# A change to a kernel

A Trainium2 kernel in raw Bass. Each change is traced through the code before it is run; then its result is given, and at the end why.

## The inputs

From the reference program:

~~~python
kernel_name = 'mk_metaformer_d2_conv_nchw256_r4_a414dd'
~~~

The reference program's inputs, by name, type and shape:

~~~text
x: float32 [8, 64, 16, 16]
L0_conv_w_off: float32 [27, 64, 3, 3]
L0_conv_b_off: float32 [27]
L0_conv_w: float32 [64, 64, 3, 3]
L0_conv_b: float32 [64]
L0_conv_gamma: float32 [64]
L0_conv_beta: float32 [64]
L0_conv_run_mean: float32 [64]
L0_conv_run_var: float32 [64]
L0_ffn_U_i: float32 [64, 64]
L0_ffn_V_i: float32 [64, 64]
L0_ffn_b_i: float32 [64]
L0_ffn_U_f: float32 [64, 64]
L0_ffn_V_f: float32 [64, 64]
L0_ffn_b_f: float32 [64]
L0_ffn_U_c: float32 [64, 64]
L0_ffn_V_c: float32 [64, 64]
L0_ffn_b_c: float32 [64]
L0_ffn_U_o: float32 [64, 64]
L0_ffn_V_o: float32 [64, 64]
L0_ffn_b_o: float32 [64]
L1_conv_offset_w: float32 [27, 64, 3, 3]
L1_conv_offset_b: float32 [27]
L1_conv_dcn_w: float32 [64, 64, 3, 3]
L1_ffn_router_w: float32 [8, 64]
L1_ffn_w1: float32 [8, 682, 64]
L1_ffn_w2: float32 [8, 64, 682]
L1_ffn_w3: float32 [8, 682, 64]
~~~

## The kernel

This version passes the check below.

~~~python
from contextlib import ExitStack
import concourse.bass as bass
from concourse import mybir
F32 = mybir.dt.float32
BF16 = mybir.dt.bfloat16
ALU = mybir.AluOpType
ACT = mybir.ActivationFunctionType
AX = mybir.AxisListType
B, C, H, W = 8, 64, 16, 16
T = H * W
BQ = B // 2
COLS = BQ * T
P = 2 * C
TAPS = 9
OFF = 3 * TAPS
PW = W + 2
PADN = PW * PW
NP = 6
KG = 3
MATS = 2 * TAPS * 2
TG = 4
NG = MATS // TG
LAG = 2
RING = 3
SLOTS = 2 * W
E = 8
HID = 682
HT = -(-HID // 128)
HP = HT * 128
NCH = 4
CH = B * T // NCH
JJ = CH // 128
def build(nc, x, consts, conv_w, conv_b, sample_w, bn, lstm_u, lstm_v, lstm_b, router, w13, w2, out):
    with ExitStack() as ctx:
        def sb(name, shape, dt=F32):
            return ctx.enter_context(nc.sbuf_tensor(name, shape, dt))
        def sem(name):
            return ctx.enter_context(nc.semaphore(name))
        bank = [ctx.enter_context(nc.psum_tensor(f"bank{i}", [P, 512], F32)) for i in range(8)]
        tent_c = sb("tent_c", [P, 2, 2, TAPS, 16])
        ident = sb("ident", [P, P])
        mean_w = sb("mean_w", [P, P])
        rank_c = sb("rank_c", [P, E])
        xs = sb("xs", [P, COLS])
        xn = sb("xn", [P, COLS + T])
        xc = sb("xc", [P, COLS])
        sq = sb("sq", [P, COLS])
        pad = [sb(f"pad{p}", [P, PADN]) for p in range(2)]
        convw = [sb(f"convw{l}", [P, 2, NP, OFF]) for l in range(2)]
        convb = sb("convb", [OFF, 2])
        samw = [sb(f"samw{l}", [P, 2, TAPS * C]) for l in range(2)]
        bnp = sb("bnp", [P, 6])
        bnw = sb("bnw", [P, 6])
        om = sb("om", [OFF, T])
        omt = [sb(f"omt{p}", [P, 2, OFF]) for p in range(2)]
        sig = [sb(f"sig{p}", [P, 2, TAPS]) for p in range(2)]
        dist = sb("dist", [P, 2, 2 * TAPS, 16])
        ndist = sb("ndist", [P, 2, 2 * TAPS, 16])
        tent = [sb(f"tent{p}", [P, 2, 2 * TAPS, 16]) for p in range(2)]
        tentx = [sb(f"tentx{p}", [P, 2, TAPS, 16]) for p in range(2)]
        st = [sb(f"st{p}", [P, 2, TAPS, 256]) for p in range(2)]
        smat = sb("smat", [P, RING, TG, 128])
        zw = [sb(f"zw{p}", [P, 2, TAPS * C]) for p in range(2)]
        osb = sb("osb", [P, 2, 2, C])
        ores = sb("ores", [P, T])
        lu = sb("lu", [P, 2, 192])
        lv = sb("lv", [C, 192])
        lb = sb("lb", [1, 192])
        ones = sb("ones", [1, 128])
        hr = sb("hr", [C, SLOTS, B])
        cand = sb("cand", [C, B, 2])
        og = sb("og", [C, B])
        hup = sb("hup", [P, 2, BQ, W])
        rw = sb("rw", [P, 2 * E])
        stage = sb("stage", [P, 2, 2 * HP])
        resid = sb("resid", [P, 2 * HP])
        wa = sb("wa", [P, E, 2 * HP], BF16)
        wb = sb("wb", [P, E, 2 * HP], BF16)
        wc = sb("wc", [P, E, 2 * HP], BF16)
        w2s = sb("w2s", [P, E, HT, C])
        def over(t, at, shape, dt=F32):
            n = 1
            for s in shape[1:]:
                n *= s
            flat = t.rearrange("p a b c -> p (a b c)")
            if dt == BF16:
                return flat[:, at:at + n // 2].bitcast(BF16)
            return flat[:, at:at + n]
        epsc = sb("epsc", [P, 2])
        st0, st1 = st[0][:, :, :, :], st[1][:, :, :, :]
        r12 = over(st0, 0, [P, 2 * COLS], BF16)
        r13 = over(st0, 1024, [P, 2 * COLS], BF16)
        x1 = over(st0, 2048, [P, COLS], BF16)
        x2 = over(st0, 2560, [P, COLS], BF16)
        x3 = over(st0, 3072, [P, COLS], BF16)
        acc = over(st1, 0, [P, 1024]).rearrange("p (j h c) -> p j h c", j=8, h=2)
        silu = over(st1, 1024, [P, 1024]).rearrange("p (u n) -> p u n", u=2)
        hid = over(st1, 2048, [P, 1536]).rearrange("p (u n) -> p u n", u=3)
        gt = over(st1, 3584, [P, 1024]).rearrange("p (k g e) -> p k g e", k=8, e=E)
        spare = smat[:, :, :, :].rearrange("p a b c -> p (a b c)")
        small = spare[:, 0:128].rearrange("p (k g) -> p k g", k=8)
        g1 = spare[:, 128:256].rearrange("p (j h e) -> p j h e", j=8, h=2)
        ge = spare[:, 256:272].rearrange("p (j h) -> p j h", j=8)
        S = {}
        def s(name):
            if name not in S:
                S[name] = sem(name)
            return S[name]
        for l in range(2):
            for n in ("pad_main", "pad_shift", "conv_done", "om_sb", "omt_ps", "omt_sb", "z_ps", "z_act",
                      "z_dve", "sig", "tent", "st_ready", "tr_done", "tr_copied", "sz_done",
                      "dist", "ndist", "tents", "osb", "out_ps", "out_sb", "res"):
                s(f"c{l}_{n}")
        for l in range(4):
            for n in ("mean", "xc", "sq", "var", "sd", "rs", "xn"):
                s(f"n{l}_{n}")
        for n in ("ld_const", "ld_x", "ld_conv", "ld_lstm", "ld_w2", "zero", "bn_a", "bn_d", "g_a", "g_b", "split_up", "tick", "tick_d", "g_c", "m_ge", "m_sm", "stage_in0", "stage_in1",
                  "split", "split_done", "l_x", "l_gi", "l_o", "l_act", "l_oact", "l_c", "l_tc", "l_h", "l_hc",
                  "l_up", "l_res", "l_init", "m_parts", "m_rep", "m_log", "m_max", "m_exp", "m_g", "m_acc0",
                  "m_h", "m_silu", "m_hid", "m_y", "m_acc", "m_tr", "m_out", "st_out"):
            s(n)
        def pixels(t, p0, p1, b4):
            return t[p0:p1, bass.ts(b4, T)]
        block = ctx.enter_context(nc.Block())
        @block.sync
        def _(sp):
            sp.dma_start(xs[0:C, :].rearrange("c (b t) -> c b t", b=BQ), x[0]).then_inc(s("ld_x"), 16)
            sp.dma_start(xs[C:P, :].rearrange("c (b t) -> c b t", b=BQ), x[1]).then_inc(s("ld_x"), 16)
            sp.dma_start(mean_w[:, :], consts[:, 0:P]).then_inc(s("ld_const"), 16)
            sp.dma_start(ident[:, :], consts[:, P:2 * P]).then_inc(s("ld_const"), 16)
            sp.dma_start(rank_c[:, :], consts[:, 2 * P:2 * P + E]).then_inc(s("ld_const"), 16)
            sp.dma_start(tent_c[:, :, :, :, :].rearrange("p a b c d -> p (a b c d)"),
                         consts[:, 2 * P + E:]).then_inc(s("ld_const"), 16)
            def load_expert(e, q):
                for hf in range(2):
                    sp.dma_start(stage[hf * C:hf * C + C, q, :], w13[e]).then_inc(s(f"stage_in{q}"), 16)
            load_expert(0, 0)
            load_expert(1, 1)
            with sp.Fori(1, E // 2) as i:
                for q in range(2):
                    sp.wait_ge(s("split"), 2 * i + q - 1)
                    load_expert(2 * i + q, q)
            for q in range(2):
                sp.wait_ge(s("m_out"), q + 1)
                for hf in range(2):
                    sp.dma_start(out[hf][:, 2 * q:2 * q + 2, :],
                                 xs[hf * C:hf * C + C, q * 512:q * 512 + 512]
                                 .rearrange("c (b t) -> c b t", b=2)).then_inc(s("st_out"), 16)
            sp.wait_ge(s("st_out"), 64)
        @block.tensor
        def _(pe):
            def norm(l, ready):
                for wait_sem, v in ready:
                    pe.wait_ge(s(wait_sem), v)
                for j in range(2):
                    nc.tensor.matmul(bank[j][:, :], mean_w[:, :], xs[:, j * 512:j * 512 + 512],
                                     start=True, stop=True).then_inc(s(f"n{l}_mean"), 1)
                for j in range(2):
                    pe.wait_ge(s(f"n{l}_sq"), j + 1)
                    nc.tensor.matmul(bank[2 + j][:, :], mean_w[:, :], sq[:, j * 512:j * 512 + 512],
                                     start=True, stop=True).then_inc(s(f"n{l}_var"), 1)
            def conv(l):
                c = f"c{l}_"
                pe.sem_inc(s(c + "tr_done"), 1 + NG)
                pe.sem_inc(s(c + "sz_done"), 1)
                pe.sem_inc(s(c + "out_ps"), 1)
                def offsets(m, p):
                    pe.wait_ge(s(c + "pad_main"), 2 * m + 2)
                    pe.wait_ge(s(c + "pad_shift"), m + 1)
                    pe.wait_ge(s(c + "omt_sb"), m)
                    img = pad[p][:, :].rearrange("p (y x) -> p y x", x=PW)
                    for j in range(NP):
                        ky, kx = j // 2, 2 * (j % 2)
                        mm = nc.tensor.matmul(bank[0][0:OFF, 0:T], convw[l][:, p, j, :],
                                              img[:, ky:ky + H, kx:kx + W], start=(j == 0), stop=(j == NP - 1))
                    mm.then_inc(s(c + "conv_done"), 1)
                    def taps(half):
                        pe.wait_ge(s(c + "z_act"), 2 * m + half)
                        pe.wait_ge(s(c + "z_dve"), 2 * m + half)
                        src = sq[:, p * T + half * 128:p * T + half * 128 + 128]
                        for j in range(2):
                            mm = nc.tensor.matmul(bank[1 + j][:, 0:288], src,
                                                  samw[l][:, p, j * 288:j * 288 + 288], start=True, stop=True)
                            mm.then_inc(s(c + "z_ps"), 1)
                    taps(0)
                    pe.wait_ge(s("ld_const"), 64)
                    pe.wait_ge(s(c + "om_sb"), m + 1)
                    for t in range(2):
                        mm = nc.tensor.transpose(bank[0][:, 256 + t * OFF:256 + (t + 1) * OFF],
                                                 om[:, t * 128:t * 128 + 128], ident[0:OFF, 0:OFF])
                    mm.then_inc(s(c + "omt_ps"), 1)
                    taps(1)
                def sample(m, p):
                    for g in range(NG + LAG):
                        if g < NG:
                            last = TG * g + TG - 1
                            pe.wait_ge(s(c + "st_ready"), 1 + 6 * m + last // (2 * KG) + 1)
                            if g >= RING:
                                pe.wait_ge(s(c + "tr_copied"), 1 + NG * m + g - RING + 1)
                            else:
                                pe.wait_ge(s(c + "tr_copied"), 1 + NG * m)
                            for k in range(TG):
                                t, tap, half = (TG * g + k) // 18, (TG * g + k) % 18 // 2, k % 2
                                mm = nc.tensor.transpose(bank[3 + g % RING][:, k * 128:k * 128 + 128],
                                                         st[p][:, t, tap, half * 128:half * 128 + 128], ident[:, :])
                            mm.then_inc(s(c + "tr_done"), 1)
                        if g >= LAG:
                            h = g - LAG
                            pe.wait_ge(s(c + "tr_copied"), 1 + NG * m + h + 1)
                            if h == 0:
                                pe.wait_ge(s(c + "z_act"), 2 * m + 2)
                                pe.wait_ge(s(c + "z_dve"), 2 * m + 2)
                            for k in range(TG):
                                a = TG * h + k
                                t, tap, half = a // 18, a % 18 // 2, k % 2
                                mm = nc.tensor.matmul(bank[6][:, (2 * p + t) * C:(2 * p + t + 1) * C],
                                                      smat[:, h % RING, k, :],
                                                      zw[p][:, half, tap * C:tap * C + C],
                                                      start=(p == 0 and a == 0), stop=(a % 18 == 17),
                                                      skip_group_check=True)
                            mm.then_inc(s(c + "sz_done"), 1)
                def turn(i):
                    pe.wait_ge(s(c + "osb"), i + 1)
                    pe.wait_ge(s(c + "out_sb"), 1 + i)
                    for t in range(2):
                        mm = nc.tensor.transpose(bank[7][:, t * 128:t * 128 + 128],
                                                 osb[:, t, :, :].rearrange("p h c -> p (h c)"), ident[:, :])
                    mm.then_inc(s(c + "out_ps"), 1)
                def pair(i, last):
                    offsets(2 * i + 1, 1)
                    sample(2 * i, 0)
                    if not last:
                        offsets(2 * i + 2, 0)
                    sample(2 * i + 1, 1)
                    turn(i)
                offsets(0, 0)
                with pe.Fori(0, BQ - 1) as i:
                    pair(i, False)
                pair(BQ - 1, True)
            pe.wait_ge(s("ld_const"), 64)
            norm(0, [("ld_x", 32)])
            pe.wait_ge(s("ld_conv"), 16 * 5)
            pe.wait_ge(s("n0_xn"), 2)
            conv(0)
            norm(1, [("c0_res", 1 + BQ)])
            pe.wait_ge(s("ld_lstm"), 16 * 3)
            pe.wait_ge(s("n1_xn"), 2)
            pe.wait_ge(s("l_init"), 4)
            def gates_x(r, q):
                for (bk, lo, m) in ((bank[q], 0, 128), (bank[2 + q], 128, C)):
                    nc.tensor.matmul(bk[0:m, 0:128], lb[:, lo:lo + m], ones[:, :],
                                     start=True, stop=False, skip_group_check=True)
                    for hf in range(2):
                        rhs = xn[:, bass.ds(r * W, COLS)].rearrange("p (b t) -> p b t", b=BQ)[:, :, 0:W]
                        nc.tensor.matmul(bk[0:m, hf * C:hf * C + C], lu[:, hf, lo:lo + m], rhs,
                                         start=False, stop=False, skip_group_check=True)
            gates_x(0, 0)
            with pe.Fori(0, H // 2) as i:
                for q in range(2):
                    for t in range(W):
                        slot = q * W + t
                        pe.wait_ge(s("l_h"), SLOTS * i + slot + 1)
                        prev = hr[:, (slot - 1) % SLOTS, :]
                        gi = bank[q][:, 0:128].rearrange("p (b t) -> p t b", t=W)[:, t, :]
                        go = bank[2 + q][0:C, 0:128].rearrange("p (b t) -> p t b", t=W)[:, t, :]
                        nc.tensor.matmul(gi, lv[:, 0:128], prev, start=False, stop=True,
                                         skip_group_check=True).then_inc(s("l_gi"), 1)
                        nc.tensor.matmul(go, lv[:, 128:192], prev, start=False, stop=True,
                                         skip_group_check=True).then_inc(s("l_o"), 1)
                        if t == 4:
                            gates_x(2 * i + q + 1, 1 - q)
            pe.wait_ge(s("ld_w2"), 48)
            norm(2, [("l_res", H + 2)])
            pe.wait_ge(s("n2_xn"), 2)
            conv(1)
            norm(3, [("c1_res", 1 + BQ)])
            pe.wait_ge(s("n3_xn"), 2)
            for j in range(8):
                mm = nc.tensor.matmul(bank[6][:, j * 16:j * 16 + 16], xn[:, j * 128:j * 128 + 128], rw[:, :],
                                      start=(j == 0), stop=True, skip_group_check=True)
            mm.then_inc(s("m_log"), 1)
            pe.wait_ge(s("m_rep"), 8)
            pe.wait_ge(s("split_done"), 1 + E)
            pe.wait_ge(s("split_up"), E)
            pe.wait_ge(s("ld_w2"), 48)
            U = NCH * HT
            with pe.Fori(0, E) as e:
                for u in range(U + 1):
                    if u < U:
                        ch, t = u // HT, u % HT
                        tok = slice(ch * CH, ch * CH + CH)
                        if u >= 2:
                            pe.wait_ge(s("m_hid"), 1 + U * e + u - 1)
                        else:
                            pe.wait_ge(s("m_hid"), 1 + U * e)
                        for k in range(2):
                            col = k * HP + t * 128
                            bk = bank[2 * k + u % 2]
                            nc.tensor.matmul(bk[:, :], wa[:, e, col:col + 128], r12[:, tok], start=True, stop=False)
                            nc.tensor.matmul(bk[:, :], wb[:, e, col:col + 128], r12[:, tok], start=False, stop=False)
                            mm = nc.tensor.matmul(bk[:, :], wc[:, e, col:col + 128], r13[:, tok],
                                                  start=False, stop=True)
                            mm.then_inc(s("m_h"), 1)
                    if u >= 1:
                        v = u - 1
                        ch, t = v // HT, v % HT
                        pe.wait_ge(s("m_hid"), 1 + U * e + v + 1)
                        if t == 0:
                            if ch >= 2:
                                pe.wait_ge(s("m_acc"), 1 + NCH * e + ch - 1)
                            else:
                                pe.wait_ge(s("m_acc"), 1 + NCH * e)
                        for j in range(JJ):
                            mm = nc.tensor.matmul(bank[4 + ch % 2][:, j * C:j * C + C],
                                                  hid[:, v % 3, j * 128:j * 128 + 128], w2s[:, e, t, :],
                                                  start=(t == 0 and j == 0), stop=(t == HT - 1),
                                                  skip_group_check=True)
                        if t == HT - 1:
                            mm.then_inc(s("m_y"), 1)
            pe.wait_ge(s("m_acc"), 1 + NCH * E)
            for j in range(8):
                mm = nc.tensor.transpose(bank[6 + j // 4][:, j % 4 * 128:j % 4 * 128 + 128],
                                         acc[:, j, :, :].rearrange("p h c -> p (h c)"), ident[:, :])
                if j % 4 == 3:
                    mm.then_inc(s("m_tr"), 1)
        @block.scalar
        def _(act):
            act.dma_start(convw[0][:, :, :, :], conv_w[0]).then_inc(s("ld_conv"), 16)
            act.dma_start(convb[:, :], conv_b).then_inc(s("ld_conv"), 16)
            act.dma_start(samw[0][:, :, :], sample_w[0]).then_inc(s("ld_conv"), 16)
            act.dma_start(bnp[:, :], bn).then_inc(s("ld_conv"), 16)
            act.dma_start(convw[1][:, :, :, :], conv_w[1]).then_inc(s("ld_conv"), 16)
            act.dma_start(samw[1][:, :, :], sample_w[1]).then_inc(s("ld_w2"), 16)
            act.dma_start(lu[:, :, :], lstm_u).then_inc(s("ld_lstm"), 16)
            act.dma_start(lv[:, :], lstm_v).then_inc(s("ld_lstm"), 16)
            act.dma_start(lb[:, :], lstm_b).then_inc(s("ld_lstm"), 16)
            act.dma_start(rw[:, :], router).then_inc(s("ld_w2"), 16)
            act.dma_start(w2s[:, :, :, :], w2).then_inc(s("ld_w2"), 16)
            def norm(l, eps):
                for j in range(2):
                    col = slice(j * 512, j * 512 + 512)
                    act.wait_ge(s(f"n{l}_xc"), j + 1)
                    nc.scalar.activation(sq[:, col], xc[:, col], ACT.Square).then_inc(s(f"n{l}_sq"), 1)
                for j in range(2):
                    col = slice(j * 512, j * 512 + 512)
                    act.wait_ge(s(f"n{l}_var"), j + 1)
                    nc.scalar.activation(sq[:, col], bank[2 + j][:, :], ACT.Sqrt,
                                         bias=epsc[:, eps:eps + 1]).then_inc(s(f"n{l}_sd"), 1)
            def conv(l):
                c = f"c{l}_"
                act.sem_inc(s(c + "tr_copied"), 1)
                act.sem_inc(s(c + "out_sb"), 1)
                def shift(m, p, b4):
                    if not (isinstance(m, int) and m == 0):
                        act.wait_ge(s(c + "z_ps"), 4 * (m - 1))
                    act.wait_ge(s(c + "pad_main"), 2 * m + 1)
                    dst = pad[p][C * (1 - p):C * (1 - p) + C, :].rearrange("c (y x) -> c y x", x=PW)
                    nc.scalar.copy(dst[:, 1:1 + H, 0:W],
                                   pixels(xn, C * p, C * p + C, b4).rearrange("c (y x) -> c y x", x=W))\
                        .then_inc(s(c + "pad_shift"), 1)
                def offsets(m, p, b4_next, more=True):
                    act.wait_ge(s(c + "conv_done"), m + 1)
                    nc.scalar.activation(om[:, :], bank[0][0:OFF, 0:T], ACT.Identity,
                                         bias=convb[:, l:l + 1]).then_inc(s(c + "om_sb"), 1)
                    act.wait_ge(s(c + "z_ps"), 4 * m + 1)
                    nc.scalar.copy(zw[p][:, 0, 0:288], bank[1][:, 0:288]).then_inc(s(c + "z_act"), 1)
                    if not (isinstance(m, int) and m == 0):
                        act.wait_ge(s(c + "tent"), 1 + m - 1)
                    act.wait_ge(s(c + "omt_ps"), m + 1)
                    nc.scalar.copy(omt[p][:, :, :].rearrange("p t k -> p (t k)"), bank[0][:, 256:256 + 2 * OFF])\
                        .then_inc(s(c + "omt_sb"), 1)
                    act.wait_ge(s(c + "z_ps"), 4 * m + 3)
                    nc.scalar.copy(zw[p][:, 1, 0:288], bank[1][:, 0:288]).then_inc(s(c + "z_act"), 1)
                    act.wait_ge(s(c + "omt_sb"), m + 1)
                    nc.scalar.activation(sig[p][:, :, :], omt[p][:, :, 2 * TAPS:OFF], ACT.Sigmoid)\
                        .then_inc(s(c + "sig"), 1)
                    if more:
                        shift(m + 1, 1 - p, b4_next)
                def copies(m, p):
                    for g in range(NG):
                        act.wait_ge(s(c + "tr_done"), 1 + NG * (m + 1) + g + 1)
                        act.wait_ge(s(c + "sz_done"), 1 + NG * m + max(g - RING + 1, 0))
                        nc.scalar.copy(smat[:, g % RING, :, :].rearrange("p k n -> p (k n)"),
                                       bank[3 + g % RING][:, :]).then_inc(s(c + "tr_copied"), 1)
                def result(i):
                    act.wait_ge(s(c + "sz_done"), 1 + NG * (2 * i + 2))
                    act.wait_ge(s(c + "out_ps"), 1 + i)
                    nc.scalar.copy(osb[:, :, :, :].rearrange("p t h c -> p h t c"),
                                   bank[6][:, 0:256].rearrange("p (h t c) -> p h t c", h=2, t=2))\
                        .then_inc(s(c + "osb"), 1)
                    act.wait_ge(s(c + "out_ps"), 1 + i + 1)
                    act.wait_ge(s(c + "res"), 1 + i)
                    if l == 0:
                        nc.scalar.activation(ores[:, :], bank[7][:, 0:T], ACT.Relu, scale=bnw[:, 2:3],
                                             bias=bnw[:, 4:5]).then_inc(s(c + "out_sb"), 1)
                    else:
                        nc.scalar.copy(ores[:, :], bank[7][:, 0:T]).then_inc(s(c + "out_sb"), 1)
                def pair(i, last):
                    offsets(2 * i + 1, 1, i + 1, not last)
                    copies(2 * i, 0)
                    if not last:
                        offsets(2 * i + 2, 0, i + 1)
                    copies(2 * i + 1, 1)
                    result(i)
                act.wait_ge(s(f"n{2 * l}_xn"), 2)
                act.wait_ge(s("zero"), 2)
                shift(0, 0, 0)
                offsets(0, 0, 0)
                with act.Fori(0, BQ - 1) as i:
                    pair(i, False)
                pair(BQ - 1, True)
            act.wait_ge(s("zero"), 4)
            norm(0, 0)
            act.wait_ge(s("ld_conv"), 16 * 5)
            nc.scalar.activation(bnw[:, 0:1], bnp[:, 3:4], ACT.Sqrt, bias=epsc[:, 1:2]).then_inc(s("bn_a"), 1)
            act.wait_ge(s("bn_d"), 5)
            conv(0)
            norm(1, 1)
            act.wait_ge(s("l_init"), 4)
            with act.Fori(0, H // 2) as i:
                for q in range(2):
                    for t in range(W):
                        slot = q * W + t
                        gates = bank[q][:, 0:128].rearrange("p (b t) -> p t b", t=W)[:, t, :]
                        gate_o = bank[2 + q][0:C, 0:128].rearrange("p (b t) -> p t b", t=W)[:, t, :]
                        act.wait_ge(s("l_gi"), SLOTS * i + slot + 1)
                        nc.scalar.activation(cand[:, :, 0], gates[0:C, :], ACT.Tanh).then_inc(s("l_act"), 1)
                        nc.scalar.activation(bank[4][0:C, 0:16].rearrange("p (b k) -> p b k", k=2)[:, :, 1],
                                             gates[C:P, :], ACT.Sigmoid).then_inc(s("l_act"), 1)
                        act.wait_ge(s("l_o"), SLOTS * i + slot + 1)
                        nc.scalar.activation(og[:, :], gate_o, ACT.Sigmoid).then_inc(s("l_oact"), 1)
                        act.wait_ge(s("l_c"), SLOTS * i + slot + 1)
                        nc.scalar.activation(bank[6][0:C, 0:B],
                                             bank[5][0:C, 0:16].rearrange("p (b k) -> p b k", k=2)[:, :, 1],
                                             ACT.Tanh).then_inc(s("l_tc"), 1)
                    act.wait_ge(s("l_h"), SLOTS * i + (q + 1) * W + 1)
                    for hf in range(2):
                        nc.scalar.copy(hup[C * hf:C * hf + C, q, :, :],
                                       hr[:, q * W:q * W + W, BQ * hf:BQ * hf + BQ].rearrange("p t b -> p b t"))\
                            .then_inc(s("l_up"), 1)
            norm(2, 0)
            conv(1)
            norm(3, 1)
            act.wait_ge(s("m_max"), 2)
            nc.scalar.activation(gt[:, 0, :, :], gt[:, 1, :, :], ACT.Exp).then_inc(s("m_exp"), 1)
            U = NCH * HT
            with act.Fori(0, E) as e:
                for u in range(U):
                    act.wait_ge(s("m_h"), 2 * U * e + 2 * u + 1)
                    nc.scalar.activation(silu[:, u % 2, :], bank[u % 2][:, :], ACT.Silu)\
                        .then_inc(s("m_silu"), 1)
        @block.gpsimd
        def _(gp):
            for p in range(2):
                nc.gpsimd.memset(pad[p][:, :], 0.0).then_inc(s("zero"), 1)
            nc.gpsimd.memset(epsc[:, 0:1], 1e-6).then_inc(s("zero"), 1)
            nc.gpsimd.memset(epsc[:, 1:2], 1e-5).then_inc(s("zero"), 1)
            def conv(l):
                c = f"c{l}_"
                def split(e, i, q):
                    gp.wait_ge(s(f"stage_in{q}"), 32 * (i + 1))
                    gp.sem_inc(s("tick"), 1)
                    nc.gpsimd.tensor_copy(wa[:, e, :], stage[:, q, :]).then_inc(s("g_a"), 1)
                    gp.wait_ge(s("g_a"), e + 1)
                    gp.wait_ge(s("split_done"), 1 + e)
                    gp.sem_inc(s("tick"), 1)
                    nc.gpsimd.tensor_tensor(resid[:, :], stage[:, q, :], wa[:, e, :], ALU.subtract)\
                        .then_inc(s("split"), 1)
                    gp.wait_ge(s("split"), e + 1)
                    nc.gpsimd.tensor_copy(wb[:, e, :], resid[:, :]).then_inc(s("g_b"), 1)
                    gp.wait_ge(s("g_b"), e + 1)
                    gp.sem_inc(s("tick"), 1)
                    nc.gpsimd.tensor_tensor(wc[0:C, e, :], resid[0:C, :], wb[0:C, e, :], ALU.subtract)\
                        .then_inc(s("split_done"), 1)
                def add(i):
                    gp.wait_ge(s(c + "out_sb"), 1 + i + 1)
                    gp.sem_inc(s("tick"), 1)
                    nc.gpsimd.tensor_tensor(pixels(xs, 0, P, i), pixels(xs, 0, P, i), ores[:, :], ALU.add)\
                        .then_inc(s(c + "res"), 1)
                def pair(i, last):
                    if l == 0:
                        split(2 * i, i, 0)
                        split(2 * i + 1, i, 1)
                    add(i)
                gp.sem_inc(s(c + "res"), 1)
                with gp.Fori(0, BQ - 1) as i:
                    pair(i, False)
                pair(BQ - 1, True)
            gp.sem_inc(s("split_done"), 1)
            conv(0)
            gp.sem_inc(s("l_res"), 2)
            xsv = xs[:, :].rearrange("p (b t) -> p b t", b=BQ)
            with gp.Fori(0, H // 2) as i:
                for q in range(2):
                    row = bass.ds((2 * i + q) * W, W)
                    gp.wait_ge(s("l_up"), 2 * (2 * i + q + 1))
                    gp.sem_inc(s("tick"), 1)
                    nc.gpsimd.tensor_tensor(xsv[:, :, row], xsv[:, :, row], hup[:, q, :, :], ALU.add)\
                        .then_inc(s("l_res"), 1)
            conv(1)
        @block.vector
        def _(dve):
            def norm(l):
                for j in range(2):
                    col = slice(j * 512, j * 512 + 512)
                    dve.wait_ge(s(f"n{l}_mean"), j + 1)
                    nc.vector.tensor_tensor(xc[:, col], xs[:, col], bank[j][:, :], ALU.subtract)\
                        .then_inc(s(f"n{l}_xc"), 1)
                for j in range(2):
                    col = slice(j * 512, j * 512 + 512)
                    dve.wait_ge(s(f"n{l}_sd"), j + 1)
                    nc.vector.reciprocal(sq[:, col], sq[:, col]).then_inc(s(f"n{l}_rs"), 1)
                    dve.wait_ge(s(f"n{l}_rs"), j + 1)
                    nc.vector.tensor_tensor(xn[:, col], xc[:, col], sq[:, col], ALU.mult)\
                        .then_inc(s(f"n{l}_xn"), 1)
            def conv(l):
                c = f"c{l}_"
                def offsets(m, p):
                    dve.wait_ge(s(c + "z_ps"), 4 * m + 2)
                    nc.vector.tensor_copy(zw[p][:, 0, 288:576], bank[2][:, 0:288]).then_inc(s(c + "z_dve"), 1)
                    dve.wait_ge(s(c + "omt_sb"), m + 1)
                    shift = omt[p][:, :, 0:2 * TAPS].unsqueeze(3).broadcast_to([P, 2, 2 * TAPS, 16])
                    nc.vector.tensor_tensor(dist[:, :, :, :], tent_c[:, :, :, :, :].rearrange("p t a k n -> p t (a k) n"),
                                            shift, ALU.add).then_inc(s(c + "dist"), 1)
                    dve.wait_ge(s(c + "dist"), m + 1)
                    nc.vector.scalar_tensor_tensor(out=ndist[:, :, :, :], in0=dist[:, :, :, :], scalar=-1.0,
                                                   in1=dist[:, :, :, :], op0=ALU.mult, op1=ALU.min)\
                        .then_inc(s(c + "ndist"), 1)
                    dve.wait_ge(s(c + "ndist"), m + 1)
                    if not (isinstance(m, int) and m == 0):
                        dve.wait_ge(s(c + "st_ready"), 1 + 6 * (m - 1))
                    nc.vector.tensor_scalar(tent[p][:, :, :, :], ndist[:, :, :, :], 1.0, 0.0, ALU.add, ALU.max)\
                        .then_inc(s(c + "tents"), 1)
                    dve.wait_ge(s(c + "z_ps"), 4 * m + 4)
                    nc.vector.tensor_copy(zw[p][:, 1, 288:576], bank[2][:, 0:288]).then_inc(s(c + "z_dve"), 1)
                    dve.wait_ge(s(c + "tents"), m + 1)
                    dve.wait_ge(s(c + "sig"), m + 1)
                    nc.vector.tensor_tensor(tentx[p][:, :, :, :], tent[p][:, :, TAPS:2 * TAPS, :],
                                            sig[p][:, :, :].unsqueeze(3).broadcast_to([P, 2, TAPS, 16]), ALU.mult)\
                        .then_inc(s(c + "tent"), 1)
                def image(m, p, b4):
                    if not (isinstance(m, int) and m < 2):
                        dve.wait_ge(s(c + "z_ps"), 4 * (m - 1))
                        dve.sem_inc(s("tick_d"), 1)
                    nc.vector.tensor_copy(
                        pad[p][:, :].rearrange("c (y x) -> c y x", x=PW)[:, 1:1 + H, 1:1 + W],
                        pixels(xn, 0, P, b4).rearrange("c (y x) -> c y x", x=W)).then_inc(s(c + "pad_main"), 1)
                    nc.vector.tensor_copy(sq[:, p * T:p * T + T], pixels(xn, 0, P, b4))\
                        .then_inc(s(c + "pad_main"), 1)
                def outer(m, p):
                    dve.wait_ge(s(c + "tent"), 1 + m + 1)
                    dve.wait_ge(s(c + "tr_done"), 1 + NG * m)
                    for t in range(2):
                        for k in range(0, TAPS, KG):
                            ty = tent[p][:, t, k:k + KG, :].unsqueeze(3).broadcast_to([P, KG, 16, 16])
                            tx = tentx[p][:, t, k:k + KG, :].unsqueeze(2).broadcast_to([P, KG, 16, 16])
                            nc.vector.tensor_tensor(
                                st[p][:, t, k:k + KG, :].rearrange("p k (y x) -> p k y x", x=16), ty, tx, ALU.mult)\
                                .then_inc(s(c + "st_ready"), 1)
                def upper(e):
                    dve.wait_ge(s("g_a"), e + 1)
                    nc.vector.tensor_copy(wc[C:P, e, :], wa[C:P, e, :]).then_inc(s("split_up"), 1)
                def pair(i, last):
                    offsets(2 * i + 1, 1)
                    if not last:
                        image(2 * i + 2, 0, i + 1)
                    outer(2 * i, 0)
                    if l == 0:
                        upper(2 * i)
                    if not last:
                        offsets(2 * i + 2, 0)
                        image(2 * i + 3, 1, i + 1)
                    outer(2 * i + 1, 1)
                    if l == 0:
                        upper(2 * i + 1)
                dve.sem_inc(s(c + "tent"), 1)
                dve.sem_inc(s(c + "st_ready"), 1)
                dve.wait_ge(s(f"n{2 * l}_xn"), 2)
                dve.wait_ge(s("zero"), 2)
                image(0, 0, 0)
                image(1, 1, 0)
                offsets(0, 0)
                with dve.Fori(0, BQ - 1) as i:
                    pair(i, False)
                pair(BQ - 1, True)
            norm(0)
            dve.wait_ge(s("bn_a"), 1)
            nc.vector.reciprocal(bnw[:, 1:2], bnw[:, 0:1]).then_inc(s("bn_d"), 1)
            dve.wait_ge(s("bn_d"), 1)
            nc.vector.tensor_tensor(bnw[:, 2:3], bnw[:, 1:2], bnp[:, 0:1], ALU.mult).then_inc(s("bn_d"), 1)
            nc.vector.tensor_tensor(bnw[:, 3:4], bnp[:, 4:5], bnp[:, 2:3], ALU.subtract).then_inc(s("bn_d"), 1)
            dve.wait_ge(s("bn_d"), 3)
            nc.vector.tensor_tensor(bnw[:, 5:6], bnw[:, 3:4], bnw[:, 2:3], ALU.mult).then_inc(s("bn_d"), 1)
            dve.wait_ge(s("bn_d"), 4)
            nc.vector.tensor_tensor(bnw[:, 4:5], bnw[:, 5:6], bnp[:, 1:2], ALU.add).then_inc(s("bn_d"), 1)
            dve.wait_ge(s("ld_const"), 64)
            conv(0)
            norm(1)
            pairs = lambda b: bank[b][0:C, 0:16]
            dve.wait_ge(s("c0_out_sb"), 1 + BQ)
            nc.vector.memset(hr[:, SLOTS - 1, :], 0.0).then_inc(s("l_init"), 1)
            nc.vector.memset(pairs(4), 0.0).then_inc(s("l_init"), 1)
            nc.vector.memset(pairs(5), 0.0).then_inc(s("l_init"), 1)
            nc.vector.memset(ones[:, :], 1.0).then_inc(s("l_init"), 1)
            nc.vector.memset(xn[:, COLS:COLS + T], 0.0).then_inc(s("l_h"), 1)
            dve.wait_ge(s("l_init"), 4)
            with dve.Fori(0, H // 2) as i:
                for q in range(2):
                    dve.wait_ge(s("l_res"), 1 + 2 * i + q)
                    for t in range(W):
                        slot = q * W + t
                        step = SLOTS * i + slot
                        dve.wait_ge(s("l_h"), step + 1)
                        nc.vector.tensor_tensor(cand[:, :, 1], hr[:, (slot - 1) % SLOTS, :],
                                                pairs(5).rearrange("p (b k) -> p b k", k=2)[:, :, 1],
                                                ALU.mult).then_inc(s("l_hc"), 1)
                        dve.wait_ge(s("l_act"), 2 * step + 2)
                        dve.wait_ge(s("l_hc"), step + 1)
                        nc.vector.tensor_tensor_scan(pairs(5), pairs(4),
                                                     cand[:, :, :].rearrange("p b k -> p (b k)"), 0.0,
                                                     ALU.mult, ALU.add).then_inc(s("l_c"), 1)
                        dve.wait_ge(s("l_oact"), step + 1)
                        dve.wait_ge(s("l_tc"), step + 1)
                        nc.vector.tensor_tensor(hr[:, slot, :], og[:, :], bank[6][0:C, 0:B], ALU.mult)\
                            .then_inc(s("l_h"), 1)
            norm(2)
            conv(1)
            dve.sem_inc(s("m_hid"), 1)
            dve.sem_inc(s("m_acc"), 1)
            norm(3)
            dve.wait_ge(s("n3_xn"), 2)
            nc.vector.tensor_copy(x1, xn[:, 0:COLS]).then_inc(s("m_parts"), 1)
            dve.wait_ge(s("m_parts"), 1)
            nc.vector.tensor_tensor(xc[:, :], xn[:, 0:COLS], x1, ALU.subtract).then_inc(s("m_parts"), 1)
            dve.wait_ge(s("m_parts"), 2)
            nc.vector.tensor_copy(x2, xc[:, :]).then_inc(s("m_parts"), 1)
            dve.wait_ge(s("m_parts"), 3)
            nc.vector.tensor_tensor(x3, xc[:, :], x2, ALU.subtract).then_inc(s("m_parts"), 1)
            dve.wait_ge(s("m_parts"), 4)
            for hf in range(2):
                tok = slice(hf * COLS, hf * COLS + COLS)
                src = slice(hf * C, hf * C + C)
                for dst, lo, part in ((r12, 0, x1), (r12, C, x2), (r13, 0, x1), (r13, C, x3)):
                    nc.vector.tensor_copy(dst[lo:lo + C, tok], part[src, :]).then_inc(s("m_rep"), 1)
            def col(k):
                return gt[:, k, :, :]
            def wide(a):
                return a.unsqueeze(2).broadcast_to([P, 16, E])
            red = [small[:, k, :] for k in range(8)]
            sm = [0]
            def note(ins):
                sm[0] += 1
                ins.then_inc(s("m_sm"), 1)
                dve.wait_ge(s("m_sm"), sm[0])
            rank = rank_c[:, :].unsqueeze(1).broadcast_to([P, 16, E])
            dve.wait_ge(s("m_log"), 1)
            logits = bank[6][:, 0:128].rearrange("p (g e) -> p g e", e=E)
            nc.vector.reduce_max(red[0], logits, AX.X).then_inc(s("m_max"), 1)
            dve.wait_ge(s("m_max"), 1)
            nc.vector.tensor_tensor(col(1), logits, wide(red[0]), ALU.subtract).then_inc(s("m_max"), 1)
            dve.wait_ge(s("m_exp"), 1)
            note(nc.vector.reduce_sum(red[1], col(0), AX.X))
            note(nc.vector.reciprocal(red[2], red[1]))
            note(nc.vector.tensor_tensor(col(2), col(0), wide(red[2]), ALU.mult))
            note(nc.vector.reduce_max(red[3], col(2), AX.X))
            note(nc.vector.tensor_tensor(col(3), col(2), wide(red[3]), ALU.is_equal))
            note(nc.vector.tensor_tensor(col(4), col(3), rank, ALU.mult))
            note(nc.vector.reduce_max(red[4], col(4), AX.X))
            note(nc.vector.tensor_tensor(col(5), col(4), wide(red[4]), ALU.is_equal))
            note(nc.vector.scalar_tensor_tensor(out=col(6), in0=col(5), scalar=-2.0, in1=col(2),
                                                op0=ALU.mult, op1=ALU.add))
            note(nc.vector.reduce_max(red[5], col(6), AX.X))
            note(nc.vector.tensor_tensor(col(3), col(6), wide(red[5]), ALU.is_equal))
            note(nc.vector.tensor_tensor(col(4), col(3), rank, ALU.mult))
            note(nc.vector.reduce_max(red[4], col(4), AX.X))
            note(nc.vector.tensor_tensor(col(7), col(4), wide(red[4]), ALU.is_equal))
            note(nc.vector.scalar_tensor_tensor(out=red[6], in0=red[3], scalar=1e-9, in1=red[5],
                                                op0=ALU.add, op1=ALU.add))
            note(nc.vector.reciprocal(red[7], red[6]))
            note(nc.vector.tensor_tensor(col(5), col(5), wide(red[3]), ALU.mult))
            note(nc.vector.tensor_tensor(col(7), col(7), wide(red[5]), ALU.mult))
            note(nc.vector.tensor_tensor(col(5), col(5), col(7), ALU.add))
            note(nc.vector.tensor_tensor(g1[:, :, :, :].rearrange("p j h e -> p (j h) e"), col(5),
                                         wide(red[7]), ALU.mult))
            note(nc.vector.memset(acc, 0.0))
            U = NCH * HT
            with dve.Fori(0, E) as e:
                dve.wait_ge(s("m_acc"), 1 + NCH * e)
                nc.vector.tensor_copy(ge[:, :, :].unsqueeze(3), g1[:, :, :, bass.ds(e, 1)]).then_inc(s("m_ge"), 1)
                dve.wait_ge(s("m_ge"), e + 1)
                def gather(ch):
                    dve.wait_ge(s("m_y"), NCH * e + ch + 1)
                    dve.wait_ge(s("m_acc"), 1 + NCH * e + ch)
                    for jj in range(JJ):
                        j, hf = ch % 2 * JJ + jj, ch // 2
                        mm = nc.vector.scalar_tensor_tensor(
                            out=acc[:, j, hf, :], in0=bank[4 + ch % 2][:, jj * C:jj * C + C],
                            scalar=ge[:, j, hf:hf + 1], in1=acc[:, j, hf, :], op0=ALU.mult, op1=ALU.add)
                    mm.then_inc(s("m_acc"), 1)
                for u in range(U):
                    dve.wait_ge(s("m_silu"), U * e + u + 1)
                    dve.wait_ge(s("m_h"), 2 * U * e + 2 * u + 2)
                    nc.vector.tensor_tensor(hid[:, u % 3, :], silu[:, u % 2, :], bank[2 + u % 2][:, :],
                                            ALU.mult).then_inc(s("m_hid"), 1)
                    if u % HT == 0 and u > 0:
                        gather(u // HT - 1)
                gather(NCH - 1)
            for q in range(2):
                dve.wait_ge(s("m_tr"), q + 1)
                nc.vector.tensor_tensor(xs[:, q * 512:q * 512 + 512], xs[:, q * 512:q * 512 + 512],
                                        bank[6 + q][:, :], ALU.add).then_inc(s("m_out"), 1)
def kernel(**inputs):
    import numpy as np
    import concourse.bacc as bacc
    from concourse.bass_utils import run_bass_kernel_spmd
    a = {k: np.asarray(v) for k, v in inputs.items()}
    f = np.float32
    q = np.arange(P)
    pos = np.arange(16)
    tap = np.arange(TAPS)
    cy = 8 * np.arange(2)[None, :, None, None] + (q // W)[:, None, None, None] - 1 \
        + (tap // 3)[None, None, :, None] - pos
    cx = 0 * cy + (q % W)[:, None, None, None] - 1 + (tap % 3)[None, None, :, None] - pos
    tents = np.stack([cy, cx], 2).reshape(P, -1)
    mean = np.kron(np.eye(2), np.ones((C, C))) / C
    rank = np.tile(E - np.arange(E), (P, 1))
    consts = np.concatenate([mean, np.eye(P), rank, tents], 1).astype(f)
    def halves(t, fill):
        return np.stack([np.concatenate([t, fill], 0), np.concatenate([fill, t], 0)], 1)
    def conv_weights(w, order):
        w = w[order]
        main = np.stack([w[:, :, ky, kx] for ky in range(3) for kx in (0, 2)], 0)
        zero = np.zeros_like(w[:, :, 0, 0])
        side = np.stack([t for ky in range(3) for t in (w[:, :, ky, 1], zero)], 0)
        return halves(main.transpose(2, 0, 1), side.transpose(2, 0, 1))
    def sample_weights(w):
        t = w.transpose(1, 2, 3, 0).reshape(C, TAPS * C)
        return halves(t, np.zeros_like(t))
    split_yx = list(range(27))
    pairs_yx = list(range(0, 18, 2)) + list(range(1, 18, 2)) + list(range(18, 27))
    conv_w = np.stack([conv_weights(a["L0_conv_w_off"], split_yx), conv_weights(a["L1_conv_offset_w"], pairs_yx)])
    conv_b = np.stack([a["L0_conv_b_off"], a["L1_conv_offset_b"][pairs_yx]], 1)
    sample_w = np.stack([sample_weights(a["L0_conv_w"]), sample_weights(a["L1_conv_dcn_w"])])
    bn = np.stack([a["L0_conv_" + k] for k in ("gamma", "beta", "run_mean", "run_var", "b", "b")], 1)
    bn = np.concatenate([bn, bn], 0)
    gates = ("c", "i", "o")
    u = np.concatenate([a["L0_ffn_U_" + k] for k in gates], 1)
    lstm_u = halves(u, np.zeros_like(u))
    lstm_v = np.concatenate([a["L0_ffn_V_" + k] for k in gates], 1)
    lstm_b = np.concatenate([a["L0_ffn_b_" + k] for k in gates])[None]
    router = np.zeros((P, 2, E), f)
    router[:C, 0], router[C:, 1] = a["L1_ffn_router_w"].T, a["L1_ffn_router_w"].T
    w13 = np.zeros((E, C, 2, HP), f)
    w13[:, :, 0, :HID] = a["L1_ffn_w1"].transpose(0, 2, 1)
    w13[:, :, 1, :HID] = a["L1_ffn_w3"].transpose(0, 2, 1)
    w2 = np.zeros((E, HP, C), f)
    w2[:, :HID] = a["L1_ffn_w2"].transpose(0, 2, 1)
    w2 = w2.reshape(E, HT, 128, C).transpose(2, 0, 1, 3)
    arrays = dict(x=a["x"], consts=consts, conv_w=conv_w, conv_b=conv_b, sample_w=sample_w, bn=bn,
                  lstm_u=lstm_u, lstm_v=lstm_v, lstm_b=lstm_b, router=router.reshape(P, 2 * E),
                  w13=w13.reshape(E, C, 2 * HP), w2=w2)
    arrays = {k: np.ascontiguousarray(v) for k, v in arrays.items()}
    nc = bacc.Bacc("TRN2", target_bir_lowering=False, num_devices=1)
    dram = {k: nc.dram_tensor(k, v.shape, F32, kind="ExternalInput").ap() for k, v in arrays.items()}
    out = nc.dram_tensor("out", (B, C, H, W), F32, kind="ExternalOutput").ap()
    split = lambda t: t.rearrange("(h b) c y x -> h c b (y x)", h=2)
    build(nc, split(dram["x"]), *[dram[k] for k in list(arrays)[1:]], split(out))
    r = run_bass_kernel_spmd(nc, [arrays], core_ids=[0])
    return r.results[0]["out"]
~~~

## The check

Each version is built for the chip and then run in the instruction-level simulator with its race detector on. The run must end, and the outputs must be finite and agree with the reference within bounds. A version can fail by a data race, a semaphore race, a deadlock, NaN or inf, wrong values, a read of memory that it has not written, or a refusal by the build. The simulator fills memory that was never written with NaN and refuses most reads of bytes that still belong to an earlier tile.

## Change 1, to the kernel above

~~~diff
--- before.py
+++ after.py
@@ -68,6 +68,9 @@
         lb = sb("lb", [1, 192])
         ones = sb("ones", [1, 128])
         hr = sb("hr", [C, SLOTS, B])
+        gate_i = sb("gate_i", [C, B, 2])
+        cell = sb("cell", [C, B, 2])
+        tcell = sb("tcell", [C, B])
         cand = sb("cand", [C, B, 2])
         og = sb("og", [C, B])
         hup = sb("hup", [P, 2, BQ, W])
@@ -425,14 +428,12 @@
                         gate_o = bank[2 + q][0:C, 0:128].rearrange("p (b t) -> p t b", t=W)[:, t, :]
                         act.wait_ge(s("l_gi"), SLOTS * i + slot + 1)
                         nc.scalar.activation(cand[:, :, 0], gates[0:C, :], ACT.Tanh).then_inc(s("l_act"), 1)
-                        nc.scalar.activation(bank[4][0:C, 0:16].rearrange("p (b k) -> p b k", k=2)[:, :, 1],
+                        nc.scalar.activation(gate_i[:, :, 1],
                                              gates[C:P, :], ACT.Sigmoid).then_inc(s("l_act"), 1)
                         act.wait_ge(s("l_o"), SLOTS * i + slot + 1)
                         nc.scalar.activation(og[:, :], gate_o, ACT.Sigmoid).then_inc(s("l_oact"), 1)
                         act.wait_ge(s("l_c"), SLOTS * i + slot + 1)
-                        nc.scalar.activation(bank[6][0:C, 0:B],
-                                             bank[5][0:C, 0:16].rearrange("p (b k) -> p b k", k=2)[:, :, 1],
-                                             ACT.Tanh).then_inc(s("l_tc"), 1)
+                        nc.scalar.activation(tcell[:, :], cell[:, :, 1], ACT.Tanh).then_inc(s("l_tc"), 1)
                     act.wait_ge(s("l_h"), SLOTS * i + (q + 1) * W + 1)
                     for hf in range(2):
                         nc.scalar.copy(hup[C * hf:C * hf + C, q, :, :],
@@ -527,8 +528,7 @@
                                                    in1=dist[:, :, :, :], op0=ALU.mult, op1=ALU.min)\
                         .then_inc(s(c + "ndist"), 1)
                     dve.wait_ge(s(c + "ndist"), m + 1)
-                    if not (isinstance(m, int) and m == 0):
-                        dve.wait_ge(s(c + "st_ready"), 1 + 6 * (m - 1))
+                    dve.wait_ge(s(c + "st_ready"), 1 + 6 * m)
                     nc.vector.tensor_scalar(tent[p][:, :, :, :], ndist[:, :, :, :], 1.0, 0.0, ALU.add, ALU.max)\
                         .then_inc(s(c + "tents"), 1)
                     dve.wait_ge(s(c + "z_ps"), 4 * m + 4)
@@ -560,29 +560,20 @@
                 def upper(e):
                     dve.wait_ge(s("g_a"), e + 1)
                     nc.vector.tensor_copy(wc[C:P, e, :], wa[C:P, e, :]).then_inc(s("split_up"), 1)
-                def pair(i, last):
-                    offsets(2 * i + 1, 1)
-                    if not last:
-                        image(2 * i + 2, 0, i + 1)
-                    outer(2 * i, 0)
-                    if l == 0:
-                        upper(2 * i)
-                    if not last:
-                        offsets(2 * i + 2, 0)
-                        image(2 * i + 3, 1, i + 1)
-                    outer(2 * i + 1, 1)
-                    if l == 0:
-                        upper(2 * i + 1)
                 dve.sem_inc(s(c + "tent"), 1)
                 dve.sem_inc(s(c + "st_ready"), 1)
                 dve.wait_ge(s(f"n{2 * l}_xn"), 2)
                 dve.wait_ge(s("zero"), 2)
                 image(0, 0, 0)
                 image(1, 1, 0)
-                offsets(0, 0)
-                with dve.Fori(0, BQ - 1) as i:
-                    pair(i, False)
-                pair(BQ - 1, True)
+                for p in range(2):
+                    offsets(p, p)
+                    outer(p, p)
+                with dve.Fori(1, BQ) as i:
+                    for p in range(2):
+                        image(2 * i + p, p, i)
+                        offsets(2 * i + p, p)
+                        outer(2 * i + p, p)
             norm(0)
             dve.wait_ge(s("bn_a"), 1)
             nc.vector.reciprocal(bnw[:, 1:2], bnw[:, 0:1]).then_inc(s("bn_d"), 1)
@@ -596,11 +587,9 @@
             dve.wait_ge(s("ld_const"), 64)
             conv(0)
             norm(1)
-            pairs = lambda b: bank[b][0:C, 0:16]
-            dve.wait_ge(s("c0_out_sb"), 1 + BQ)
             nc.vector.memset(hr[:, SLOTS - 1, :], 0.0).then_inc(s("l_init"), 1)
-            nc.vector.memset(pairs(4), 0.0).then_inc(s("l_init"), 1)
-            nc.vector.memset(pairs(5), 0.0).then_inc(s("l_init"), 1)
+            nc.vector.memset(gate_i[:, :, :], 0.0).then_inc(s("l_init"), 1)
+            nc.vector.memset(cell[:, :, :], 0.0).then_inc(s("l_init"), 1)
             nc.vector.memset(ones[:, :], 1.0).then_inc(s("l_init"), 1)
             nc.vector.memset(xn[:, COLS:COLS + T], 0.0).then_inc(s("l_h"), 1)
             dve.wait_ge(s("l_init"), 4)
@@ -612,16 +601,16 @@
                         step = SLOTS * i + slot
                         dve.wait_ge(s("l_h"), step + 1)
                         nc.vector.tensor_tensor(cand[:, :, 1], hr[:, (slot - 1) % SLOTS, :],
-                                                pairs(5).rearrange("p (b k) -> p b k", k=2)[:, :, 1],
-                                                ALU.mult).then_inc(s("l_hc"), 1)
+                                                cell[:, :, 1], ALU.mult).then_inc(s("l_hc"), 1)
                         dve.wait_ge(s("l_act"), 2 * step + 2)
                         dve.wait_ge(s("l_hc"), step + 1)
-                        nc.vector.tensor_tensor_scan(pairs(5), pairs(4),
+                        nc.vector.tensor_tensor_scan(cell[:, :, :].rearrange("p b k -> p (b k)"),
+                                                     gate_i[:, :, :].rearrange("p b k -> p (b k)"),
                                                      cand[:, :, :].rearrange("p b k -> p (b k)"), 0.0,
                                                      ALU.mult, ALU.add).then_inc(s("l_c"), 1)
                         dve.wait_ge(s("l_oact"), step + 1)
                         dve.wait_ge(s("l_tc"), step + 1)
-                        nc.vector.tensor_tensor(hr[:, slot, :], og[:, :], bank[6][0:C, 0:B], ALU.mult)\
+                        nc.vector.tensor_tensor(hr[:, slot, :], og[:, :], tcell[:, :], ALU.mult)\
                             .then_inc(s("l_h"), 1)
             norm(2)
             conv(1)
~~~

### Trace

1. Hunks in the diff's order.
 - Allocations: adds SBUF `gate_i` [64, 8, 2], `cell` [64, 8, 2] and `tcell` [64, 8], 160 bytes per partition in total.
 - Scalar recurrence: the sigmoid output moves from bank 4 to `gate_i`. The tanh input moves from bank 5 to `cell`, and its output from bank 6 to `tcell`.
 - Vector `offsets`: the wait on `st_ready` becomes `1 + 6 * m`, for every m.
 - Vector `conv` schedule: `pair` is removed, with its image, offsets, outer and upper calls. A straight order for m = 0, 1 and a loop over i = 1..3 replace it.
 - Vector recurrence set-up: `pairs` and the wait on `c0_out_sb` go, and the memsets target `gate_i` and `cell`.
 - Vector recurrence body: the multiply, the scan and the last multiply use the SBUF names.

2. New buffers: who writes them first? `memset(gate_i...)` and `memset(cell...)` each increment `l_init`, and the scalar, tensor and vector loops all wait for `l_init` 4. `gate_i[:, :, 0]` stays zero and `[:, :, 1]` is written by the sigmoid each step. `tcell` is written before `l_tc`, and the vector engine waits for `l_tc` step + 1 before reading it. No unwritten byte is read.

3. Can step 1's sigmoid overwrite `gate_i` while step 0's scan reads it? The sigmoid waits for `l_gi` 2. That matmul waits for `l_h` 2, which the multiply into `hr[:, 0]` gives after `l_tc` 1, itself after `l_c` 1 from the scan. The same chain protects `cell`: the scan of step 1 comes after `l_h` 2, hence after the tanh has read `cell`. `cand[:, :, 1]` reads `cell` after that same `l_h`. Ordered at every step.

4. Legality. The scan has two SBUF inputs, both starting at partition 0, so the Trainium skill's warning on inputs from different quadrants does not apply. The last multiply, `og` with `tcell`, is likewise at partition 0. The scalar engine may read PSUM and write SBUF, and all the new data is fp32.

5. Does the removed wait `dve.wait_ge(s("c0_out_sb"), 1 + BQ)` leave a hole? It guarded banks 4 and 5, which are no longer memset. `norm(1)` also waits for means that the tensor engine issues only after `c0_res` 5. Nothing depends on the lost wait.

6. The stricter `st_ready` wait: for m = 0 it needs 1, given by `dve.sem_inc(s(c + "st_ready"), 1)`. For m = 1 it needs 7, and outer(0) with its six increments comes before offsets(1). For m = 7 it needs 43, which is 1 + 42 from outer(0..6). Every increment precedes its wait in the vector queue, so it cannot block. It also covers the reads of `tent[p]` by outer(m - 2).

7. Does the new order deadlock against the other queues? First trips: offsets(0) needs `z_ps` 2 and 4 and `omt_sb` 1, all from offsets(0) on tensor and scalar, fed by image(0) and shift(0). outer(0) needs `tr_done` 1 and outer(1) needs 10. `pe.sem_inc(s(c + "tr_done"), 1 + NG)` gives 10 at once, so outer(1) does not wait for sample(0).
 After offsets(1) the scalar engine sits in shift(2), waiting for `pad_main` 5. image(2) supplies it after outer(1), needing only `z_ps` 4. That frees copies(0), and so sample(0).

8. Middle trip, i = 1. offsets(2) needs `z_ps` 10 and 12, from tensor offsets(2) after sample(0); image(2) gave `pad_main` 6 and shift(2) gave `pad_shift` 3. outer(2) needs `tr_done` 19, which is 10 + 9 after sample(0). image(3) needs `z_ps` 8 and releases shift(3), then copies(1), then sample(1). offsets(3) needs `z_ps` 14, after sample(1) and turn(0). turn(0) and result(0) wait on nothing later from the vector engine. outer(3) needs `tr_done` 28, which sample(1) gives.

9. Last trip, i = 3: m = 6 and 7. outer(7) needs `tr_done` 64 = 10 + 54, reached after sample(5). `more` is false for scalar offsets(7), so no shift(8) waits for a missing image. Images are 0..7 with `b4` = 0, 0, 1, 1, 2, 2, 3, 3, as shift uses. The convolution runs to its end.

10. Overwrites under the new order: `pad[p]` and `sq` of m are rewritten after `z_ps` 4(m - 1), which covers offsets(m - 2). `st[p]` of m is rewritten after `tr_done` 1 + 9m, which covers sample(m - 2). `zw[p]` is rewritten after a tap matmul issued behind sample(m - 2), and matmuls complete in program order. `dist` of m is rewritten after `ndist` m has been waited for. All closed.

11. The removed block also held `if l == 0: upper(2 * i)` and `upper(2 * i + 1)`. Is `upper` called anywhere in the new text? The new lines call only image, offsets and outer; `def upper(e)` remains as context with no caller. Its body had two effects: it wrote `wc[C:P, e, :]` and did `.then_inc(s("split_up"), 1)`.

12. Who else increments `split_up`? The gpsimd `split` increments `g_a`, `split`, `g_b` and `split_done`, and writes only `wc[0:C, e, :]`. No other line increments `split_up`, so it stays at 0.

13. Who waits for it? The tensor engine, before the expert loop: `pe.wait_ge(s("split_up"), E)`, with E = 8. It gets there after norm(3), the router matmuls, `m_rep` 8 and `split_done` 9, all of which arrive. It then waits for ever on 0 >= 8. The scalar engine blocks on `m_h` 1, the vector engine on `m_silu` 1, and sync on `m_out` 1. The unwritten upper half of `wc`, which would hold NaN, is never read, because its matmuls lie behind that wait.

14. Weighing: the recurrence edits and the new order close on every wait traced. The missing `upper` calls leave a wait with no increment, on every schedule, and it precedes any read of the unwritten `wc` rows. The forecast is a hang of the tensor engine at `split_up` before the first expert.

Verdict before the run: it deadlocks (chance of passing: 2 in 100).

### Result

The version deadlocked.

~~~text
DeadlockException: Deadlock detected!
simulate(): machine quiescent with 6 timeline(s) still parked — deadlock:
  The program has branches, so an instruction said to be still to come may never run.
  Core 0: PE is stuck at I-1559 (EventSemaphore, just after kernel.py:282): split_up (Sem182) is 0 and must be >= 8. Nothing found on this core adds to it.
  Core 0: PL is stuck at I-4442 (EventSemaphore, just after kernel.py:479): barrier_Pool_Activation_PE_DVE_SP_gather (Sem96) is 0 and must be >= 4. SP I-4439 (Drain, just after kernel.py:149) would add 1, but comes 5 instructions after I-90, where SP is stuck; 3 more instructions would add to it.
  Core 0: SP is stuck at I-90 (DMACopy, kernel.py:149): m_out (Sem217) is 0 and must be >= 1. DVE I-4425 (TensorTensor, kernel.py:699) would add 1, but comes 96 instructions after I-4569, where DVE is stuck; 1 more instruction would add to it.
  Core 0: DVE is stuck at I-4569 (FusedRegOps, just before kernel.py:692): m_silu (Sem212) is 0 and must be >= 1. ACT I-3029 (Activation, kernel.py:451) would add 1, but ACT is stuck at it; 23 more instructions would add to it.
  Core 0: ACT is stuck at I-3029 (Activation, kernel.py:451): m_h (Sem211) is 0 and must be >= 1. PE I-1582 (Matmult, kernel.py:304) would add 1, but comes 9 instructions after I-1559, where PE is stuck; 47 more instructions would add to it.
~~~

## Trying a fix

Steps 11 to 13 found this: PE's `split_up` is 0 of 8 because no call of `upper` remains. A repair must supply all eight calls. `upper(2)` directly after `outer(2)` would deadlock before `image(3)`; hence each couple goes after its second `outer`.

~~~diff
--- before.py
+++ after.py
@@ -570,4 +570,7 @@
                     offsets(p, p)
                     outer(p, p)
+                if l == 0:
+                    for e in range(2):
+                        upper(e)
                 with dve.Fori(1, BQ) as i:
                     for p in range(2):
@@ -575,4 +578,7 @@
                         offsets(2 * i + p, p)
                         outer(2 * i + p, p)
+                    if l == 0:
+                        for p in range(2):
+                            upper(2 * i + p)
             norm(0)
             dve.wait_ge(s("bn_a"), 1)
~~~

Two calls before the loop and two in each of three trips give `split_up` 8 and fill the upper rows of `wc`. The new risk is the wait on `g_a`: `upper(2)` needs `add(0)`, hence `result(0)`, whose `shift(3)` needs `image(3)`, now already issued. Later trips follow the same pattern. The expert loop has not yet run, so a hidden fault there remains possible, though its text is unchanged. Chance of passing: 93 in 100.

The patched version passed the check.

The passing run confirms the eight calls and their places; the patched version was not run on a chip. This cures the fault: the upper rows of `wc` are written again. It gives up the earlier place of `upper(2 * i)`, now behind `outer(2 * i + 1, 1)`. All eight calls after the loop would serve too (not run). The forecast's "`result(0)`, whose `shift(3)`" is wrong: `shift(3)` belongs to the scalar engine's `offsets(2, 0, i + 1)`, ahead of `copies(1)` and `result(0)`.

## Why change 1 failed

The deciding rule comes from the code: a wait for at least a count ends only if the increments that the program issues add up to at least that count. Before the change, `pair` called `upper` twice for each i from 0 to 3, which made the eight. Removing the wait instead would have exposed the unwritten rows (not run). A chip would hang too: the Trainium skill's page on debugging hangs lists unsatisfiable semaphore waits as a cause.

The trace in hindsight. The forecast was right, and steps 11 to 13 decided it.

Step 12 is loose in one clause: `split` "writes only `wc[0:C, e, :]`". It also writes `wa[:, e, :]`, `resid` and `wb[:, e, :]`, and increments `tick`; only within `wc` is it limited to rows 0:C. Step 11 counts two effects of `upper` and leaves out its wait on `g_a`, which decides where the calls may stand. The finding is unaffected. `tr_done` 64 = 10 + 54 and `st_ready` 43 hold when recomputed.

The failing run shows both convolutions finishing under the straight order, so no deadlock lay there. The patched version keeps that order and passes.

To carry over. When a change rewrites a schedule and deletes the function that held its calls, list each helper that was called there, check that what it wrote is still written wherever it is read, and count the increments left on its semaphores against every wait left on them.
